# Routing of the previous batch in the dense-and-router stage spread over both token groups of a batch, with PSUM fill numbers and waits renumbered

A Trainium2 kernel in raw Bass, reviewed for correctness before it was run.

## The reference

~~~python
import numpy as np
import jax
import jax.numpy as jnp
def _softmax(x, axis=-1):
    return jax.nn.softmax(x, axis=axis)
def _gelu(x):
    return jax.nn.gelu(x, approximate=True)
def _silu(x):
    return jax.nn.silu(x)
def _sigmoid(x):
    return jax.nn.sigmoid(x)
def _layernorm(x, axis=-1, eps=1e-05):
    m = jnp.mean(x, axis=axis, keepdims=True)
    v = jnp.var(x, axis=axis, keepdims=True)
    return (x - m) / jnp.sqrt(v + eps)
def _scatter_add(tgt, idx, src, axis=0):
    return tgt.at[idx].add(src)
def _segment_sum(src, seg, n):
    return jax.ops.segment_sum(src, seg, n)
kernel_name = 'mk_adaln_d2_jaxref_r4_c106ce'
def setup_inputs(seed: int=0):
    np.random.seed(seed)
    _w = jnp.asarray
    def _L0_attn_setup():
        import math
        import jax, jax.numpy as jnp
        import numpy as np
        N_HEADS = 16
        def _phi(x, rf, m):
            norms_sq = jnp.sum(x * x, axis=-1, keepdims=True)
            proj = jnp.einsum('bhtd,md->bhtm', x, rf)
            scale = jnp.exp(-norms_sq * 0.5) / math.sqrt(m)
            return jnp.concatenate([jnp.cos(proj), jnp.sin(proj)], axis=-1) * scale
        key = jax.random.key(seed)
        ks = jax.random.split(key, 6)
        B, T, D = (2, 1024, 256)
        m, dh = (64, D // N_HEADS)
        x = jax.random.normal(ks[0], (B, T, D), dtype=jnp.float32)
        s = 1.0 / math.sqrt(D)
        wq = jax.random.normal(ks[1], (D, D), dtype=jnp.float32) * s
        wk = jax.random.normal(ks[2], (D, D), dtype=jnp.float32) * s
        wv = jax.random.normal(ks[3], (D, D), dtype=jnp.float32) * s
        wo = jax.random.normal(ks[4], (D, D), dtype=jnp.float32) * s
        rf = jax.random.normal(ks[5], (m, dh), dtype=jnp.float32) / math.sqrt(dh)
        return {'x': x, 'wq': wq, 'wk': wk, 'wv': wv, 'wo': wo, 'rf': rf}
    _L0_attn_in = _L0_attn_setup()
    def _L0_ffn_setup():
        import jax, jax.numpy as jnp
        import numpy as np
        B, S, H = (2, 512, 256)
        E_ROUTED = 8
        TOP_K = 2
        I = 512
        key = jax.random.key(seed)
        ks = jax.random.split(key, 9)
        s = 0.02
        return {'x': jax.random.normal(ks[0], (B, S, H), dtype=jnp.float32), 'shared_gate': jax.random.normal(ks[1], (I, H), dtype=jnp.float32) * s, 'shared_up': jax.random.normal(ks[2], (I, H), dtype=jnp.float32) * s, 'shared_down': jax.random.normal(ks[3], (H, I), dtype=jnp.float32) * s, 'gate_w': jax.random.normal(ks[4], (E_ROUTED, H, I), dtype=jnp.float32) * s, 'up_w': jax.random.normal(ks[5], (E_ROUTED, H, I), dtype=jnp.float32) * s, 'down_w': jax.random.normal(ks[6], (E_ROUTED, I, H), dtype=jnp.float32) * s, 'router_w': jax.random.normal(ks[7], (E_ROUTED, H), dtype=jnp.float32) * s, 'routing_bias': jnp.zeros((E_ROUTED,), dtype=jnp.float32)}
    _L0_ffn_in = _L0_ffn_setup()
    _L0_c = _w((lambda *s: np.random.randn(*s).astype(np.float32) * 0.05)(4, 256))
    _L0_wmod = _w((lambda *s: np.random.randn(*s).astype(np.float32) * 0.05)(256, 6 * 256) * 256 ** (-0.5))
    def _L1_attn_setup():
        import jax, jax.numpy as jnp
        import numpy as np
        B, L, D = (2, 2048, 256)
        key = jax.random.key(seed)
        ks = jax.random.split(key, 6)
        x = jax.random.normal(ks[0], (B, L, D), dtype=jnp.float32)
        mag = jnp.abs(jax.random.normal(ks[1], (D,), dtype=jnp.float32))
        ang = (2.0 * np.pi * jnp.arange(D) / D).astype(jnp.float32)
        phazor_real = mag * jnp.cos(ang)
        phazor_imag = mag * jnp.sin(ang)
        phazor_init_real = jax.random.normal(ks[2], (D,), dtype=jnp.float32)
        phazor_init_imag = jax.random.normal(ks[3], (D,), dtype=jnp.float32)
        last_conv_real = jax.random.normal(ks[4], (D,), dtype=jnp.float32)
        last_conv_imag = jax.random.normal(ks[5], (D,), dtype=jnp.float32)
        return {'x': x, 'phazor_real': phazor_real, 'phazor_imag': phazor_imag, 'phazor_init_real': phazor_init_real, 'phazor_init_imag': phazor_init_imag, 'last_conv_real': last_conv_real, 'last_conv_imag': last_conv_imag}
    _L1_attn_in = _L1_attn_setup()
    def _L1_ffn_setup():
        import jax, jax.numpy as jnp
        import numpy as np
        NUM_EXPERTS = 8
        TOP_K = 2
        CAP_RATIO = 1.25
        INIT_STD = 0.02
        key = jax.random.key(seed)
        k1, k2, k3, k4 = jax.random.split(key, 4)
        B, T, H, F = (4, 512, 256, 1024)
        x = jax.random.normal(k1, (B, T, H), jnp.float32)
        router_w = jax.random.normal(k2, (NUM_EXPERTS, H), jnp.float32) * INIT_STD
        w1 = jax.random.normal(k3, (NUM_EXPERTS, H, F), jnp.float32) * INIT_STD
        w2 = jax.random.normal(k4, (NUM_EXPERTS, F, H), jnp.float32) * INIT_STD
        return {'x': x, 'router_w': router_w, 'w1': w1, 'w2': w2}
    _L1_ffn_in = _L1_ffn_setup()
    _L1_c = _w((lambda *s: np.random.randn(*s).astype(np.float32) * 0.05)(4, 256))
    _L1_wmod = _w((lambda *s: np.random.randn(*s).astype(np.float32) * 0.05)(256, 6 * 256) * 256 ** (-0.5))
    _d = {'L0_attn_x': _L0_attn_in['x'], 'L0_attn_wq': _L0_attn_in['wq'], 'L0_attn_wk': _L0_attn_in['wk'], 'L0_attn_wv': _L0_attn_in['wv'], 'L0_attn_wo': _L0_attn_in['wo'], 'L0_attn_rf': _L0_attn_in['rf'], 'L0_ffn_shared_gate': _L0_ffn_in['shared_gate'], 'L0_ffn_shared_up': _L0_ffn_in['shared_up'], 'L0_ffn_shared_down': _L0_ffn_in['shared_down'], 'L0_ffn_gate_w': _L0_ffn_in['gate_w'], 'L0_ffn_up_w': _L0_ffn_in['up_w'], 'L0_ffn_down_w': _L0_ffn_in['down_w'], 'L0_ffn_router_w': _L0_ffn_in['router_w'], 'L0_ffn_routing_bias': _L0_ffn_in['routing_bias'], 'L0_c': _L0_c, 'L0_wmod': _L0_wmod, 'L1_attn_phazor_real': _L1_attn_in['phazor_real'], 'L1_attn_phazor_imag': _L1_attn_in['phazor_imag'], 'L1_attn_phazor_init_real': _L1_attn_in['phazor_init_real'], 'L1_attn_phazor_init_imag': _L1_attn_in['phazor_init_imag'], 'L1_attn_last_conv_real': _L1_attn_in['last_conv_real'], 'L1_attn_last_conv_imag': _L1_attn_in['last_conv_imag'], 'L1_ffn_router_w': _L1_ffn_in['router_w'], 'L1_ffn_w1': _L1_ffn_in['w1'], 'L1_ffn_w2': _L1_ffn_in['w2'], 'L1_c': _L1_c, 'L1_wmod': _L1_wmod}
    _x0 = _d['L0_attn_x']
    _d['L0_attn_x'] = jax.random.normal(jax.random.fold_in(jax.random.key(seed), 1), (4, 1024, 256), dtype=_x0.dtype)
    del _x0
    return _d
def reference(L0_attn_x, L0_attn_wq, L0_attn_wk, L0_attn_wv, L0_attn_wo, L0_attn_rf, L0_ffn_shared_gate, L0_ffn_shared_up, L0_ffn_shared_down, L0_ffn_gate_w, L0_ffn_up_w, L0_ffn_down_w, L0_ffn_router_w, L0_ffn_routing_bias, L0_c, L0_wmod, L1_attn_phazor_real, L1_attn_phazor_imag, L1_attn_phazor_init_real, L1_attn_phazor_init_imag, L1_attn_last_conv_real, L1_attn_last_conv_imag, L1_ffn_router_w, L1_ffn_w1, L1_ffn_w2, L1_c, L1_wmod):
    def _L0_attn_ref(x, wq, wk, wv, wo, rf):
        import math
        import jax, jax.numpy as jnp
        import numpy as np
        N_HEADS = 16
        def _phi(x, rf, m):
            norms_sq = jnp.sum(x * x, axis=-1, keepdims=True)
            proj = jnp.einsum('bhtd,md->bhtm', x, rf)
            scale = jnp.exp(-norms_sq * 0.5) / math.sqrt(m)
            return jnp.concatenate([jnp.cos(proj), jnp.sin(proj)], axis=-1) * scale
        B, T, D = x.shape
        H = N_HEADS
        Dh = D // H
        m = rf.shape[0]
        def heads(w):
            return (x @ w.T).reshape(B, T, H, Dh).transpose(0, 2, 1, 3)
        Q, K, V = (heads(wq), heads(wk), heads(wv))
        Qf = _phi(Q, rf, m)
        Kf = _phi(K, rf, m)
        KV = jnp.einsum('bhnd,bhnv->bhdv', Kf, V)
        QKV = jnp.einsum('bhnd,bhdv->bhnv', Qf, KV)
        K_sum = jnp.sum(Kf, axis=2)
        Z = jnp.maximum(jnp.einsum('bhnd,bhd->bhn', Qf, K_sum)[..., None], 1e-06)
        out = (QKV / Z).transpose(0, 2, 1, 3).reshape(B, T, D)
        return out @ wo.T
    def _L0_ffn_ref(x, shared_gate, shared_up, shared_down, gate_w, up_w, down_w, router_w, routing_bias):
        import jax, jax.numpy as jnp
        import numpy as np
        B, S, H = (2, 512, 256)
        E_ROUTED = 8
        TOP_K = 2
        I = 512
        b, s, h = x.shape
        shared = jnp.einsum('bsi,hi->bsh', jax.nn.silu(jnp.einsum('bsh,ih->bsi', x, shared_gate)) * jnp.einsum('bsh,ih->bsi', x, shared_up), shared_down)
        logits = jnp.einsum('bsh,eh->bse', x, router_w) + routing_bias
        probs = jax.nn.sigmoid(logits)
        scores, indices = jax.lax.top_k(probs, TOP_K)
        scores = scores / jnp.sum(scores, axis=-1, keepdims=True)
        t = b * s
        xf = x.reshape(t, h)
        idx = indices.reshape(t, TOP_K)
        sc = scores.reshape(t, TOP_K)
        w = jnp.zeros((t, E_ROUTED), dtype=x.dtype)
        w = w.at[jnp.arange(t)[:, None], idx].add(sc)
        g = jax.nn.silu(jnp.einsum('th,ehi->tei', xf, gate_w))
        u = jnp.einsum('th,ehi->tei', xf, up_w)
        combined = jnp.einsum('tei,eih,te->th', g * u, down_w, w)
        return shared + combined.reshape(b, s, h)
    def _L1_attn_ref(x, phazor_real, phazor_imag, phazor_init_real, phazor_init_imag, last_conv_real, last_conv_imag):
        import jax, jax.numpy as jnp
        import numpy as np
        B, L, D = (2, 2048, 256)
        b, length, dim = x.shape
        dtype = x.dtype
        ph = jnp.exp(-(phazor_real * phazor_real + phazor_imag * phazor_imag)) * jnp.exp(1j * jnp.arctan2(phazor_imag, phazor_real))
        prog = jnp.power(ph[None, :], jnp.arange(length)[:, None])
        pinit = phazor_init_real + 1j * phazor_init_imag
        filt = prog * pinit[None, :]
        filt_fft = jnp.fft.fft(filt, n=2 * length, axis=0)
        x_fft = jnp.fft.fft(x.astype(jnp.complex64), n=2 * length, axis=1)
        conv = jnp.fft.ifft(filt_fft[None, :, :] * x_fft, axis=1)[:, :length, :]
        last = (last_conv_real + 1j * last_conv_imag)[None, None, :]
        conv_with_past = conv + last * prog[None, :, :] * ph[None, None, :]
        return conv_with_past.real.astype(dtype)
    def _L1_ffn_ref(x, router_w, w1, w2):
        import jax, jax.numpy as jnp
        import numpy as np
        NUM_EXPERTS = 8
        TOP_K = 2
        CAP_RATIO = 1.25
        INIT_STD = 0.02
        B, T, H = x.shape
        E, K = (NUM_EXPERTS, TOP_K)
        xf = x.reshape(-1, H)
        N = xf.shape[0]
        P = N * K
        capacity = int(CAP_RATio * N * K / E) + 1 if False else int(CAP_RATIO * N * K / E) + 1
        logits = xf @ router_w.T
        probs = jax.nn.softmax(logits, axis=-1)
        k_probs, k_idx = jax.lax.top_k(probs, K)
        k_probs = k_probs / jnp.sum(k_probs, axis=-1, keepdims=True)
        flat_e = k_idx.reshape(-1)
        onehot = jax.nn.one_hot(flat_e, E, dtype=jnp.int32)
        rank = jnp.take_along_axis(jnp.cumsum(onehot, axis=0) - 1, flat_e[:, None], axis=1)[:, 0]
        keep = rank < capacity
        slot = jnp.minimum(rank, capacity - 1)
        token_id = jnp.arange(P) // K
        dispatched = jnp.where(keep[:, None], xf[token_id], 0.0)
        buf = jnp.zeros((E, capacity, H), x.dtype).at[flat_e, slot].add(dispatched)
        h = jax.nn.silu(jnp.einsum('ech,ehf->ecf', buf, w1))
        out_buf = jnp.einsum('ecf,efh->ech', h, w2)
        pair_out = out_buf[flat_e, slot] * keep[:, None].astype(x.dtype)
        combined = jnp.sum(pair_out.reshape(N, K, H) * k_probs[..., None], axis=1)
        return combined.reshape(B, T, H) + x
    x = L0_attn_x
    mod = (_silu(L0_c) @ L0_wmod).reshape(L0_c.shape[0], 6, 1, -1)
    sa, ca, ga, sb, cb, gb = (mod[:, 0], mod[:, 1], mod[:, 2], mod[:, 3], mod[:, 4], mod[:, 5])
    ga = (2 * (ga >= 0) - 1) * jnp.maximum(jnp.abs(ga), 0.25)
    gb = (2 * (gb >= 0) - 1) * jnp.maximum(jnp.abs(gb), 0.25)
    h = _layernorm(x, axis=-1) * (1 + ca) + sa
    x = x + ga * _L0_attn_ref(h, L0_attn_wq, L0_attn_wk, L0_attn_wv, L0_attn_wo, L0_attn_rf)
    h = _layernorm(x, axis=-1) * (1 + cb) + sb
    x = x + gb * _L0_ffn_ref(h, L0_ffn_shared_gate, L0_ffn_shared_up, L0_ffn_shared_down, L0_ffn_gate_w, L0_ffn_up_w, L0_ffn_down_w, L0_ffn_router_w, L0_ffn_routing_bias)
    mod = (_silu(L1_c) @ L1_wmod).reshape(L1_c.shape[0], 6, 1, -1)
    sa, ca, ga, sb, cb, gb = (mod[:, 0], mod[:, 1], mod[:, 2], mod[:, 3], mod[:, 4], mod[:, 5])
    ga = (2 * (ga >= 0) - 1) * jnp.maximum(jnp.abs(ga), 0.25)
    gb = (2 * (gb >= 0) - 1) * jnp.maximum(jnp.abs(gb), 0.25)
    h = _layernorm(x, axis=-1) * (1 + ca) + sa
    x = x + ga * _L1_attn_ref(h, L1_attn_phazor_real, L1_attn_phazor_imag, L1_attn_phazor_init_real, L1_attn_phazor_init_imag, L1_attn_last_conv_real, L1_attn_last_conv_imag)
    h = _layernorm(x, axis=-1) * (1 + cb) + sb
    x = x + gb * _L1_ffn_ref(h, L1_ffn_router_w, L1_ffn_w1, L1_ffn_w2)
    return x
_drawn_inputs = setup_inputs
def setup_inputs(seed=0):
    import zlib
    import numpy as np
    out = dict(_drawn_inputs(seed))
    spreads = {'L0_ffn_routing_bias': (0.0, 0.8)}
    factors = {'L0_attn_wq': 8.0,
     'L0_attn_wk': 2.733,
     'L0_attn_wv': 2.737,
     'L0_attn_wo': 2.788,
     'L0_attn_rf': 8.0,
     'L0_ffn_shared_gate': 8.0,
     'L0_ffn_shared_up': 8.0,
     'L0_ffn_shared_down': 8.0,
     'L0_ffn_gate_w': 8.0,
     'L0_ffn_up_w': 8.0,
     'L0_ffn_down_w': 8.0,
     'L0_ffn_router_w': 8.0,
     'L0_c': 2.766,
     'L1_attn_last_conv_imag': 10.643,
     'L1_ffn_router_w': 5.384,
     'L1_ffn_w1': 4.672,
     'L1_ffn_w2': 4.644,
     'L1_attn_last_conv_real': 6.481}
    for name, (base, spread) in spreads.items():
        noise = np.random.default_rng([zlib.crc32(name.encode()), seed]).standard_normal(out[name].shape)
        drawn = base * np.exp(spread * noise) if base else spread * noise
        out[name] = jnp.asarray(drawn.astype(out[name].dtype))
    for name, factor in factors.items():
        out[name] = (out[name] * factor).astype(out[name].dtype)
    return out
~~~

## The kernel before

This version passed the check below.

Parts that the change does not touch are left out, as marked.

~~~python
import math
from contextlib import ExitStack
import numpy as np
import concourse.bass as bass
from concourse import mybir
F32 = mybir.dt.float32
F32R = mybir.dt.float32r
I32 = mybir.dt.int32
U32 = mybir.dt.uint32
ACT = mybir.ActivationFunctionType
ALU = mybir.AluOpType
AXX = mybir.AxisListType.X
P = 128
BATCH, SEQ, D = 4, 1024, 256
TOK = BATCH * SEQ
NT = TOK // P
TPB = SEQ // P
KD = D // P
G = 512
TPG = G // P
NG = TOK // G
HEADS, DH, FEAT = 16, 16, 64
HPK = P // DH
PAIRS = HEADS // 2
VA = DH + 2
EPS = 1e-5
QN_MAX = 165.0
ROUND = 1.5 * 2.0 ** 23
E = 8
# ... lines 30 to 34 left out
ROUTE_STEPS = (37, 51)
CAP = int(1.25 * TOK * 2 / E) + 1
# ... lines 37 to 39 left out
STATS_STEPS = 19
ZERO = 512
DROP = 1 << 20
SHIFT_A, SCALE_A, GATE_A, SHIFT_B, SCALE_B, GATE_B = range(6)
# ... lines 44 to 53 left out
def build_program(nc, A, out, stop=99):
    ctx = ExitStack()
    with ctx:
        def sb(name, shape, dt=F32, stack=ctx):
            return stack.enter_context(nc.sbuf_tensor(name, shape, dt))
        def sem(name):
            return ctx.enter_context(nc.semaphore(name))
        S = {}
# ... lines 62 to 73 left out
        mod_rows = [nc.dram_tensor(f"mod_rows{l}", (BATCH, 6 * D), F32) for l in range(2)]
        slots0 = nc.dram_tensor("slots0", (E * STRIDE0 + SPARE0 * BLK0, D), F32)
        slots1 = nc.dram_tensor("slots1", (E * SLOTS1, D), F32)
        y0 = nc.dram_tensor("y0", (NB0 * BLK0, D), F32)
        y1 = nc.dram_tensor("y1", (E * SLOTS1, D), F32)
# ... lines 79 to 96 left out
def experts_of(nc, A, env, layer):
    with ExitStack() as st:
        sb = lambda n, s, dt=F32: st.enter_context(nc.sbuf_tensor(f"{n}{layer}", s, dt))
# ... lines 100 to 110 left out
def setup(nc, A, env):
    with ExitStack() as st:
        sb = lambda n, s, dt=F32: st.enter_context(nc.sbuf_tensor(n, s, dt))
        sem = lambda n: st.enter_context(nc.semaphore(n))
# ... lines 115 to 121 left out
        ps = st.enter_context(nc.psum_tensor("mod_ps", [BATCH, 2, 3, 512], F32))
# ... lines 123 to 245 left out
def attention(nc, A, env):
    with ExitStack() as st:
        sb = lambda n, s, dt=F32: st.enter_context(nc.sbuf_tensor("at_" + n, s, dt))
        sem = lambda n: st.enter_context(nc.semaphore("at_" + n))
        bank = lambda n: st.enter_context(nc.psum_tensor("at_" + n, [P, 512], F32))
        x, ident, modb, half_pi = (env[k] for k in ("x", "ident", "modb", "half_pi"))
        NGB = SEQ // G
        HP = PAIRS // KD
# ... lines 254 to 295 left out
        MM_HT, MM_QK, MM_S = KD * NGB, 2 * KD * NGB, 2
        MM_BATCH = MM_HT + MM_QK + MM_S
        MM_RB = MM_BATCH - MM_HT
        DD_V, DD_N, DD_O = TPB // 2, KD * NGB, TPB // 2
        DD_BATCH = DD_V + DD_N + DD_O
        U_K = 2 * TPB
        UNITS = KD * NGB
        U_BATCH = U_K + HP * UNITS
# ... lines 304 to 318 left out
        def _(pool):
# ... lines 320 to 333 left out
            with pool.Fori(0, BATCH) as b:
                for u in range(DD_O):
                    pool.wait_ge(dd_done, b * DD_BATCH + DD_V + DD_N + u + 1 + 2)
                    xx = x[:, bass.ds(b * TPB + 2 * u, 2), :]
                    pool.tensor_tensor(xx, xx, att[:, u % 2], ALU.add).then_inc(x_done, 1)
        @block.tensor
        def _(pe):
# ... lines 341 to 346 left out
            with pe.Fori(0, BATCH) as b:
# ... lines 348 to 352 left out
                def dd_bank():
                    i = df()
                    pe.wait_ge(dd_done, b * DD_BATCH + i)
                    return dd[(i - 1) % 2]
                def project(u):
# ... lines 358 to 413 left out
                for t in range(TPB):
# ... lines 415 to 420 left out
                    if t == 0:
                        pe.wait_ge(dd_done, b * DD_BATCH + DD_V + 2)
                        pe.wait_ge(ks_ready, b + 1)
                    pe.wait_ge(feat_ready, b * U_BATCH + 2 * t + 2 + 2)
# ... lines 425 to 549 left out
        def _(dve):
# ... lines 551 to 553 left out
            def make_h(b, tiles):
                for t in tiles:
                    T = b * TPB + t
# ... lines 557 to 560 left out
            def batch(b, last):
                make_h(b, range(TPG, TPB))
                dve.wait_ge(ks_ready, b + 1)
                for t2 in range(DD_V):
                    dve.wait_ge(dd_ready, b * DD_BATCH + t2 + 1)
                    dve.tensor_tensor(va[:, 2 * t2:2 * t2 + 2],
                                      dd[t2 % 2][:, :].rearrange("p (t h v) -> p t h v", t=2, v=DH),
                                      ks[:, 2 * t2:2 * t2 + 2, 0, :].unsqueeze(3).to_broadcast([P, 2, HEADS, DH]),
                                      ALU.mult).then_inc(dd_done, 1)
                for g in range(NGB):
                    for j in range(KD):
                        u = DD_V + KD * g + j
                        dve.wait_ge(dd_ready, b * DD_BATCH + u + 1)
                        i = dve.tensor_scalar(floor[:, j, g * G:(g + 1) * G], dd[u % 2][:, :], QN_MAX, None, ALU.min)
                        i.then_inc(dd_done, 1)
                        dve.wait_ge(dd_done, b * DD_BATCH + u + 1 + 2)
                        dve.sem_inc(qn_ready, 1)
                def reduce_turns(us):
# ... lines 579 to 595 left out
                def divide(n):
                    N = b * UNITS + n
# ... lines 598 to 602 left out
                def gate_out(g):
                    for t2 in range(TPG // 2):
# ... lines 605 to 607 left out
                        dve.tensor_tensor(att[:, u % 2], dd[u % 2][:, :].rearrange("p (t d) -> p t d", d=D),
                                          modb[:, bass.ds(b, 1), GATE_A, :].to_broadcast([P, 2, D]), ALU.mult
                                          ).then_inc(dd_done, 1)
                reduce_turns(range(U_K))
                unit_turns(0)
# ... lines 613 to 627 left out
def recurrence(nc, A, env):
    with ExitStack() as st:
        sb = lambda n, s, dt=F32: st.enter_context(nc.sbuf_tensor("rc_" + n, s, dt))
        sem = lambda n: st.enter_context(nc.semaphore("rc_" + n))
        bank = lambda n: st.enter_context(nc.psum_tensor("rc_" + n, [P, 512], F32))
# ... lines 633 to 642 left out
        with nc.Block() as block:
# ... lines 644 to 651 left out
            def _(dve):
# ... lines 653 to 656 left out
                def ts(out, in0, s1, s2, op0, op1=None):
                    dve.tensor_scalar(out, in0, s1, s2, op0, *([op1] if op1 is not None else [])).then_inc(tab, 1)
                    dve.wait_ge(tab, n())
                def tt(out, in0, in1, op):
# ... lines 661 to 747 left out
        NGB = SEQ // G
        UB = TPB // 2
        block = st.enter_context(nc.Block())
        @block.gpsimd
        def _(pool):
            pool.sem_inc(x_done, 2)
            with pool.Fori(0, BATCH) as b:
# ... lines 755 to 760 left out
                for u in range(UB):
                    pool.wait_ge(dd_done, b * UB + u + 1 + 2)
                    xx = x[:, bass.ds(b * TPB + 2 * u, 2), :]
                    pool.tensor_tensor(xx, xx, gated[:, u % 2], ALU.add).then_inc(x_done, 1)
        @block.tensor
        def _(pe):
            pe.sem_inc(h_used, TPG)
            with pe.Fori(0, BATCH) as b:
# ... lines 769 to 775 left out
                for u in range(UB):
                    pe.wait_ge(dd_done, b * UB + u + 1)
                    for t in range(2):
                        for k in range(KD):
                            c = (2 * u + t) * P
                            i = pe.transpose(dd[u % 2][:, t * D + k * P:t * D + (k + 1) * P], yT[:, k, c:c + P], ident[:, :])
                    i.then_inc(dd_ready, 1)
        @block.scalar
# ... lines 784 to 790 left out
        def _(dve):
            dve.sem_inc(dd_done, 2)
            with dve.Fori(0, BATCH) as b:
                for t in range(TPB):
                    T = b * TPB + t
# ... lines 796 to 801 left out
                for k in range(KD):
                    decay = rho[:, k:k + 1].to_broadcast([P, SEQ])
                    for i, ready in enumerate((re_ready, im_ready)):
                        dve.wait_ge(ready, b * KD + k + 1)
                        dve.tensor_tensor_scan(r[:, k, i, :], decay, r[:, k, i, :], first[:, i, k:k + 1], ALU.mult, ALU.add
                                               ).then_inc(scanned, 1)
                    dve.wait_ge(scanned, (b * KD + k) * 2 + 2)
# ... lines 809 to 813 left out
                for u in range(UB):
                    dve.wait_ge(dd_ready, b * UB + u + 1)
                    dve.wait_ge(x_done, b * UB + u + 1)
                    dve.tensor_tensor(gated[:, u % 2], dd[u % 2][:, :].rearrange("p (t d) -> p t d", d=D),
                                      modb[:, bass.ds(b, 1), GATE_A, :].to_broadcast([P, 2, D]), ALU.mult
                                      ).then_inc(dd_done, 1)
def dense_and_router(nc, A, env, layer):
    with ExitStack() as st:
        sb = lambda n, s, dt=F32: st.enter_context(nc.sbuf_tensor(f"dn{layer}_" + n, s, dt))
        sem = lambda n: st.enter_context(nc.semaphore(f"dn{layer}_" + n))
        bank = lambda n: st.enter_context(nc.psum_tensor(f"dn{layer}_" + n, [P, 512], F32))
        x, ident, modb, before, ones = (env[k] for k in ("x", "ident", "modb", "before", "ones"))
        weight, put, get = (env[k] for k in ("weight", "put", "get"))
        shared = layer == 0
        STRIDE = STRIDE0 if shared else SLOTS1
        FK = FF0 // P
        WIN, WOUT = 2 * KD * FF0, FK * D
# ... lines 831 to 834 left out
        hT = sb("hT", [P, KD, G])
        if shared:
            raw = sb("raw", [P, WIN + WOUT])
            w_part = sb("w", [P, 2, WIN + WOUT], F32R)
# ... lines 839 to 858 left out
        upp = [bank(f"up{i}") for i in range(2)]
        dd = [bank(f"dd{i}") for i in range(2)]
        w_loaded, h_ready, h_used, h_kept, xs_ready, hT_done = (
            sem("w_loaded"), sem("h_ready"), sem("h_used"), sem("h_kept"), sem("xs_ready"), sem("hT_done"))
        dd_ready, dd_done, x_done = sem("dd_ready"), sem("dd_done"), sem("x_done")
        step, exp_in, exp_done, both_ready, const_ready, routed, sent, logits_ready = (
            sem(k) for k in ("step", "exp_in", "exp_done", "both_ready", "const_ready", "routed", "sent", "logits_ready"))
        if shared:
            w_hi, w_ready, hs_hi, hs_done, gu_ready, silu_ready, a_ready, a_hi, a_done, tabled, padded = (
                sem(k) for k in ("w_hi", "w_ready", "hs_hi", "hs_done", "gu_ready", "silu_ready", "a_ready", "a_hi",
                                 "a_done", "tabled", "padded"))
        block = st.enter_context(nc.Block())
        NGB = SEQ // G
        DDB = NGB * (1 + 2 * shared) + 2
        PASSES = ((0, 0), (0, 1), (1, 0))
        def fills_before(b):
            return 0 if isinstance(b, int) and b == 0 else b * DDB - 2
        def sweep(engine, body):
            body(0, True, False)
# ... lines 878 to 881 left out
        def _(sp):
            if shared:
                for k, lo, hi, n in (("sgT", 0, WIN // 2, FF0), ("suT", WIN // 2, WIN, FF0), ("sdT", WIN, WIN + WOUT, D)):
                    sp.dma_start(raw[:, lo:hi].rearrange("p (k n) -> p k n", n=n), A[k].rearrange("(k p) n -> p k n", p=P)
                                 ).then_inc(w_loaded, 16)
                sp.dma_start(bias[:, :], A["L0_ffn_routing_bias"].rearrange("(o e) -> o e", o=1).to_broadcast([P, E])
                             ).then_inc(w_loaded, 16)
            sp.dma_start(rw[:], A[f"rw{layer}T"].rearrange("(k p) n -> p k n", p=P)).then_inc(w_loaded, 16)
            if shared:
                sp.wait_ge(tabled, 1)
                for e in range(E):
# ... lines 893 to 899 left out
        def _(pool):
            pool.iota(order[:, :], pattern=[[-1, E]], base=E, channel_multiplier=0,
                      allow_small_or_imprecise_dtypes=True).then_inc(const_ready, 1)
            pool.iota(base[:, :], pattern=[[STRIDE, E]], base=0, channel_multiplier=0,
                      allow_small_or_imprecise_dtypes=True).then_inc(const_ready, 1)
            pool.memset(count[:, :], 0.0).then_inc(const_ready, 1)
            if shared:
                pool.wait_ge(w_hi, 1)
                pool.tensor_tensor(w_part[:, 1], raw[:, :], w_part[:, 0].bitcast(F32), ALU.subtract).then_inc(w_ready, 1)
            pool.sem_inc(x_done, 2 if shared else TPG)
            pool.wait_ge(env["zeroed"], 16 * env["zero_dmas"])
            slots = env[f"slots{layer}"].ap()
            def send(b):
                pool.wait_ge(routed, b + 1)
                pool.wait_ge(h_kept, (b + 1) * TPB + TPG)
                for t in range(b * TPB, (b + 1) * TPB):
                    for c in range(2):
                        pool.indirect_dma_start(slots, bass.IndirectOffsetOnAxis(ap=put[:, c, t:t + 1], axis=0),
                                                hall[:, t, :], None, bounds_check=slots.shape[0] - 1,
                                                oob_is_err=False).then_inc(sent, 16)
            def add(b, g):
                gi = b * NGB + g
                if shared:
                    for u in range(2):
                        pool.wait_ge(dd_done, fills_before(b) + 2 + (3 * g + 1 + u + 1) + (2 if b > 0 else 0))
                        xx = x[:, gi * TPG + 2 * u:gi * TPG + 2 * u + 2, :]
                        pool.tensor_tensor(xx, xx, gated[:, u], ALU.add).then_inc(x_done, 1)
                else:
                    for t in range(TPG):
                        T = gi * TPG + t
                        pool.wait_ge(gh_ready, T + 1)
                        pool.tensor_tensor(x[:, T], x[:, T], gh[:, t], ALU.add).then_inc(x_done, 1)
            for b in range(BATCH):
                add(b, 0)
                if b > 0:
                    send(b - 1)
                add(b, 1)
            send(BATCH - 1)
            pool.wait_ge(sent, 16 * 2 * NT)
        @block.tensor
        def _(pe):
            pe.sem_inc(h_used, TPG)
            pe.wait_ge(w_loaded, 16 * (1 + 4 * shared))
            def transposes(gi):
                pe.wait_ge(hs_done if shared else hT_done, gi * KD + KD)
                for t in range(TPG):
                    pe.wait_ge(h_ready, gi * TPG + t + 1)
# ... lines 947 to 957 left out
            def bank_from(b):
                df = counter()
                def dd_bank():
                    i = df()
                    pe.wait_ge(dd_done, fills_before(b) + i)
                    return dd[(i - 1) % 2]
                return dd_bank
            def body(b, first, last):
                dd_bank = bank_from(b)
                for g in range(NGB):
                    gi = b * NGB + g
                    pe.wait_ge(hT_done, gi * KD + 2 * KD)
                    bk = dd_bank()
                    for t in range(TPG):
                        for k in range(KD):
                            i = pe.matmul(bk[:, t * E:(t + 1) * E], hT[:, k, t * P:(t + 1) * P], rw[:, k, :],
                                          start=k == 0, stop=k == KD - 1)
                    i.then_inc(dd_ready, 1)
                    if shared:
                        if first and g == 0:
                            pe.wait_ge(w_ready, 1)
                        pe.wait_ge(hs_done, gi * KD + 2 * KD)
                        for f in range(FK):
                            pe.wait_ge(a_ready, gi * FK + f + 1)
                            for m, bkk in enumerate((gp, upp)):
                                for k in range(KD):
                                    c = (m * KD + k) * FF0 + f * P
                                    for q, (pw, ph) in enumerate(PASSES):
                                        i = pe.matmul(bkk[f % 2][:, :], w_part[:, pw, c:c + P], hs[:, ph, k, :],
                                                      start=k == 0 and q == 0, stop=k == KD - 1 and q == 2)
                            i.then_inc(gu_ready, 1)
                            if g == 0 and f == 1 and not first:
                                ranks(b - 1, dd_bank)
                    if not (last and g == NGB - 1):
                        transposes(gi + 1)
                    if not shared and g == 0 and not first:
                        ranks(b - 1, dd_bank)
                    if shared:
                        for u in range(2):
                            bk = dd_bank()
                            for t in range(2):
                                for k in range(FK):
                                    c = (2 * u + t) * P
                                    if c == 0:
                                        pe.wait_ge(a_done, gi * FK + k + 1)
                                    for q, (pa, pw) in enumerate(PASSES):
                                        i = pe.matmul(bk[:, t * D:(t + 1) * D], aT[:, pa, k, c:c + P],
                                                      w_part[:, pw, WIN + k * D:WIN + (k + 1) * D],
                                                      start=k == 0 and q == 0, stop=k == FK - 1 and q == 2)
                            i.then_inc(dd_ready, 1)
            sweep(pe, body)
            ranks(BATCH - 1, bank_from(BATCH))
        @block.scalar
        def _(act):
            act.sem_inc(h_kept, TPG)
            act.sem_inc(hT_done, KD)
            if shared:
                act.wait_ge(w_loaded, 16 * 5)
                act.activation(w_part[:, 0], raw[:, :], ACT.Copy).then_inc(w_hi, 1)
            def keep(gi):
                for t in range(TPG):
                    T = gi * TPG + t
                    act.wait_ge(h_ready, T + 1)
                    act.activation(row(hall, T), h[:, t], ACT.Copy).then_inc(h_kept, 1)
            def copy_hT(gi):
                act.wait_ge(h_used, (gi + 1) * TPG + TPG)
                for j in range(KD):
                    act.activation(hT[:, j, :], tp[j][:, :], ACT.Copy).then_inc(hT_done, 1)
                if shared:
                    for j in range(KD):
                        act.activation(hs[:, 0, j, :], tp[j][:, :], ACT.Copy).then_inc(hs_hi, 1)
            keep(0)
            copy_hT(0)
            def exponentials(b):
                act.wait_ge(exp_in, b + 1)
                act.activation(prob[:], work[:], ACT.Exp, scale=-1.0 if shared else 1.0).then_inc(exp_done, 1)
            def body(b, first, last):
                for g in range(NGB):
                    gi = b * NGB + g
                    if not shared and g == 0 and not first:
                        exponentials(b - 1)
                    if shared:
                        def round_a(f):
                            act.wait_ge(a_ready, gi * FK + f + 1 + 2)
                            act.activation(aT[:, 0, f, :], a[:, f % 2], ACT.Copy).then_inc(a_hi, 1)
                        for f in range(FK):
                            act.wait_ge(gu_ready, gi * FK + f + 1)
                            act.activation(silu[:, f % 2], gp[f % 2][:, :], ACT.Silu).then_inc(silu_ready, 1)
                            if f > 0:
                                round_a(f - 1)
                            if g == 0 and f == 0 and not first:
                                exponentials(b - 1)
                        round_a(FK - 1)
                    if not (last and g == NGB - 1):
                        keep(gi + 1)
                        copy_hT(gi + 1)
# ... lines 1054 to 1056 left out
        def _(dve):
            if shared:
                dve.sem_inc(a_ready, 2)
                dve.sem_inc(hs_done, KD)
            dve.sem_inc(dd_done, 2)
            dve.sem_inc(step, 1)
            def over_e(ap):
# ... lines 1064 to 1066 left out
            def route(b):
                n = counter()
                tiles = slice(b * TPB, (b + 1) * TPB) if isinstance(b, int) else bass.ds(b * TPB, TPB)
                flat = lambda ap: ap.rearrange("p t e -> p (t e)")
                def done(k=1):
                    dve.wait_ge(step, b * ROUTE_STEPS[layer] + n(k) + 1)
                def probabilities():
                    dve.wait_ge(logits_ready, NGB * (b + 1))
                    dve.wait_ge(step, b * ROUTE_STEPS[layer] + 1)
                    if shared:
                        dve.tensor_tensor(work[:], logits[:], over_t(bias[:, :]), ALU.add).then_inc(exp_in, 1)
                    else:
# ... lines 1079 to 1081 left out
                def normalise():
                    dve.wait_ge(exp_done, b + 1)
                    if shared:
                        dve.tensor_scalar(work[:], prob[:], 1.0, None, ALU.add).then_inc(step, 1)
                        done()
# ... lines 1087 to 1095 left out
                def largest(c, m):
# ... lines 1097 to 1101 left out
                    done()
                    found = choice[:, c, tiles] if shared else pick[:, :]
                    dve.tensor_reduce(found, work[:], AXX, ALU.max).then_inc(step, 1)
                    done()
                    dve.tensor_tensor(m[:], work[:], over_e(found), ALU.is_equal).then_inc(step, 1)
                    done()
                def second():
                    dve.scalar_tensor_tensor(out=flat(prob[:]), in0=flat(m1[:]), scalar=-4.0, in1=flat(prob[:]),
                                             op0=ALU.mult, op1=ALU.add).then_inc(step, 1)
                    done()
                    largest(1, m2)
                    dve.tensor_tensor(both[:], m1[:], m2[:], ALU.add).then_inc(both_ready, 1)
                def shares():
                    dve.tensor_tensor(pick[:, :], best[:, 0], best[:, 1], ALU.add).then_inc(step, 1)
                    done()
                    dve.reciprocal(slot[:, :], pick[:, :]).then_inc(step, 1)
                    done()
                    for c in range(2):
                        dve.tensor_tensor(weight[:, c, tiles], best[:, c], slot[:, :], ALU.mult).then_inc(step, 1)
                    done(2)
                def ranks():
                    F = fills_before(b + 1) + 1
                    if isinstance(b, int) and b == BATCH - 1:
                        F = fills_before(BATCH)
                    lo, hi = (dd[0], dd[1]) if isinstance(b, int) and b == BATCH - 1 else (dd[1], dd[0])
                    dve.wait_ge(dd_ready, F + 2)
                    total = hi[:, 0:TPB * E].rearrange("p (t e) -> p t e", e=E)
                    for e in range(E):
                        dve.tensor_tensor_scan(run[:, :, e], ones[:, 0:TPB], total[:, :, e], count[:, e:e + 1], ALU.mult,
                                               ALU.add).then_inc(step, 1)
                    done(E)
                    dve.tensor_tensor(rank[:], run[:], total, ALU.subtract).then_inc(step, 1)
                    dve.tensor_copy(count[:, :], run[:, TPB - 1, :]).then_inc(step, 1)
                    done(2)
                    dve.tensor_tensor(rank[:], rank[:], lo[:, 0:TPB * E].rearrange("p (t e) -> p t e", e=E), ALU.add
                                      ).then_inc(step, 1)
                    done()
                    dve.sem_inc(dd_done, 2)
                    dve.tensor_tensor(work[:], rank[:], over_t(base[:, :]), ALU.add).then_inc(step, 1)
                    done()
                def slots_of(c, m):
                    dve.tensor_tensor(prob[:], m[:], work[:], ALU.mult).then_inc(step, 1)
                    done()
                    dve.tensor_reduce(slot[:, :], prob[:], AXX, ALU.add).then_inc(step, 1)
                    done()
                    if shared:
                        dve.tensor_copy(sent_to[:, c, tiles], slot[:, :]).then_inc(step, 1)
                        dve.tensor_copy(put[:, c, tiles], slot[:, :]).then_inc(step, 1)
# ... lines 1150 to 1177 left out
            def make_h(gi, batch):
                for t in range(TPG):
                    T = gi * TPG + t
                    dve.wait_ge(h_used, T + 1)
                    dve.wait_ge(h_kept, T + 1)
                    modulate(dve, env, T, h[:, t], xs[:, t % 2], batch, SHIFT_B, SCALE_B, xs_ready, T + 1
                             ).then_inc(h_ready, 1)
                    if not shared:
                        dve.wait_ge(h_ready, T + 1)
                        dve.wait_ge(x_done, T + 1)
# ... lines 1188 to 1190 left out
            make_h(0, 0)
            if shared:
                rest_of_hT(0)
            dve.wait_ge(const_ready, 3)
            if shared:
                dve.wait_ge(w_loaded, 16 * 5)
            def body(b, first, last):
                df = counter()
                pieces = None if first else route(b - 1)
                for g in range(NGB):
                    gi = b * NGB + g
                    if not (last and g == NGB - 1):
                        make_h(gi + 1, b + (g + 1) // NGB)
                    if g == 0 and pieces:
                        pieces[0]()
                        dve.wait_ge(exp_in, b)
                    k = df()
                    dve.wait_ge(dd_ready, fills_before(b) + k)
                    dve.tensor_copy(logits[:, g * TPG:(g + 1) * TPG, :],
                                    dd[(k - 1) % 2][:, 0:TPG * E].rearrange("p (t e) -> p t e", e=E)).then_inc(dd_done, 1)
                    dve.wait_ge(dd_done, fills_before(b) + k + 2)
                    dve.sem_inc(logits_ready, 1)
                    if not shared:
                        if g == 0 and pieces:
                            for piece in pieces[1:]:
                                piece()
                            df(2)
                        continue
                    def rest_of_a(f):
                        dve.wait_ge(a_hi, gi * FK + f + 1)
                        dve.tensor_tensor(aT[:, 1, f, :], a[:, f % 2], aT[:, 0, f, :].bitcast(F32), ALU.subtract
                                          ).then_inc(a_done, 1)
                    for f in range(FK):
                        dve.wait_ge(silu_ready, gi * FK + f + 1)
                        if f >= 2:
                            dve.wait_ge(a_done, gi * FK + f - 1)
                        dve.tensor_tensor(a[:, f % 2], upp[f % 2][:, :], silu[:, f % 2], ALU.mult).then_inc(a_ready, 1)
                        if f > 0:
                            rest_of_a(f - 1)
                        if g == 0 and pieces and f > 0:
                            for piece in ((pieces[1], pieces[2], pieces[3]), (pieces[4], pieces[5]),
                                          (pieces[6], pieces[7]))[f - 1]:
                                piece()
                    if g == 0 and pieces:
                        df(2)
                    rest_of_a(FK - 1)
                    if not (last and g == NGB - 1):
                        rest_of_hT(gi + 1)
                    for u in range(2):
                        k = df()
                        dve.wait_ge(dd_ready, fills_before(b) + k)
                        dve.wait_ge(x_done, gi * 2 + u + 1)
                        dve.tensor_tensor(gated[:, u], dd[(k - 1) % 2][:, :].rearrange("p (t d) -> p t d", d=D),
                                          modb[:, bass.ds(b, 1), GATE_B, :].to_broadcast([P, 2, D]), ALU.mult
                                          ).then_inc(dd_done, 1)
            sweep(dve, body)
            for piece in route(BATCH - 1):
                piece()
            if shared:
                block_table(nc, dve, sb, env, order, base, count, ones, choice, sent_to, step,
                            BATCH * ROUTE_STEPS[0] + 1, tabled)
def block_table(nc, dve, sb, env, order, base, count, ones, choice, sent_to, step, start, tabled):
    need, upto, begin, term = (sb(k, [P, E]) for k in ("need", "upto", "begin", "term"))
    block_id, number, first = (sb(k, [P, NB0]) for k in ("block_id", "number", "first"))
    mine = sb("mine", [P, 2 * NT, E])
    past, within = sb("past", [P, NB0, E]), sb("within", [P, NB0, E])
# ... lines 1257 to 1285 left out
    done()
    dve.tensor_reduce(first[:, :], within[:], AXX, ALU.add).then_inc(step, 1)
    dve.tensor_scalar(number[:, :], past[:, :, E - 1], need[:, 0:1], None, ALU.mult).then_inc(step, 1)
    done(2)
    dve.tensor_tensor(first[:, :], first[:, :], number[:, :], ALU.add).then_inc(step, 1)
    done()
    dve.scalar_tensor_tensor(out=env["first_slot"][0:1, :], in0=block_id[0:1, :], scalar=float(BLK0), in1=first[0:1, :],
                             op0=ALU.mult, op1=ALU.add).then_inc(step, 1)
    dve.scalar_tensor_tensor(out=term[:, :], in0=begin[:, :], scalar=float(BLK0), in1=base[:, :], op0=ALU.mult,
# ... lines 1295 to 1305 left out
def expert_blocks(nc, A, env, layer):
    with ExitStack() as st:
        sb = lambda n, s, dt=F32: st.enter_context(nc.sbuf_tensor(f"ex{layer}_" + n, s, dt))
        sem = lambda n: st.enter_context(nc.semaphore(f"ex{layer}_" + n))
        bank = lambda n: st.enter_context(nc.psum_tensor(f"ex{layer}_" + n, [P, 512], F32))
        ident = env["ident"]
        gated = layer == 0
        FF = FF0 if gated else FF1
        FK = FF // P
        R = P if gated else RT1
        BLK = TPG * R
        NBLK = NB0 if gated else E * NB1
        SAME = 1 if gated else NB1
        NSETS = NBLK // SAME
        AHEAD = 2 if gated else 1
        BODY = 2 * SAME
        LOOPS = (NBLK - AHEAD * SAME) // BODY
        WIN = (1 + gated) * KD * FF
        WOUT = FK * D
        NA = 2 if gated else 4
        SPLIT = 0 if gated else 1
# ... lines 1327 to 1336 left out
        upp = [bank(f"up{i}") for i in range(NA)] if gated else None
        dd = [bank(f"dd{i}") for i in range(2)]
        w_loaded = [sem(f"w_loaded{i}") for i in range(AHEAD)]
        w_hi, w_ready = sem("w_hi"), sem("w_ready")
        rows_loaded = [sem(f"rows_loaded{i}") for i in range(2)]
        y_stored = [sem(f"y_stored{i}") for i in range(2)]
        rows_used, hT_hi, hT_done, gu_ready, silu_ready, a_ready, a_hi, a_done, dd_ready, dd_done = (
            sem(k) for k in ("rows_used", "hT_hi", "hT_done", "gu_ready", "silu_ready", "a_ready", "a_hi", "a_done",
                             "dd_ready", "dd_done"))
        block = st.enter_context(nc.Block())
        src = env[f"slots{layer}"].ap()
        dst = env[f"y{layer}"].ap()
        n_w = 3 if gated else 2
        FREE = 4 * SAME
        PIECES = (slice(0, WIN), slice(WIN, WIN + WOUT))
        PASSES = ((0, 0), (0, 1), (1, 0))
# ... lines 1353 to 1358 left out
        def last(i, s):
            return isinstance(i, int) and i * BODY + s == NBLK - 1
        def next_set(i, s, k=1):
            v = i * 2 + s // SAME + k
            return None if isinstance(v, int) and v >= NSETS else v
        @block.sync
        def _(sp):
            def load_weights(v, buf):
# ... lines 1367 to 1372 left out
                sp.wait_ge(w_ready, v + 1)
                for name, lo, hi in names:
                    sp.dma_start(staging[buf][:, lo:hi].rearrange("p (k n) -> p k n", n=D if lo == WIN else FF),
                                 A[name][bass.ds(e, 1)].rearrange("o (k p) n -> p (o k) n", p=P)
                                 ).then_inc(w_loaded[buf], 16)
            def slots_of(n):
                if not gated:
                    return bass.ds(n * BLK, BLK)
                return bass.ds(sp.value_load(env["first_slot"][0:1, bass.ds(n, 1)], min_val=0,
# ... lines 1382 to 1391 left out
            def body(n, i, s):
# ... lines 1393 to 1395 left out
                if s % SAME == 0 and v is not None:
                    load_weights(v, (s // SAME) % AHEAD)
                sp.wait_ge(dd_done, 2 * n + 2 + 2)
                sp.dma_start(dst[bass.ds(n * BLK, BLK), :].rearrange("(t p) d -> p t d", p=R), ysb[0:R, s % 2]
                             ).then_inc(y_stored[s % 2], 16)
# ... lines 1401 to 1419 left out
        def _(pe):
# ... lines 1421 to 1436 left out
            def body(n, i, s):
# ... lines 1438 to 1451 left out
                for u in range(2):
                    pe.wait_ge(dd_done, 2 * n + u + 1)
                    for t in range(2):
                        for k in range(FK):
# ... lines 1456 to 1503 left out
        def _(dve):
# ... lines 1505 to 1516 left out
            def body(n, i, s):
# ... lines 1518 to 1536 left out
                for u in range(2):
                    dve.wait_ge(dd_ready, 2 * n + u + 1 + FREE)
                    dve.tensor_copy(ysb[0:R, s % 2, 2 * u:2 * u + 2, :],
                                    dd[u][0:R, :].rearrange("p (t d) -> p t d", d=D)).then_inc(dd_done, 1)
            sweep(dve, body)
def combine(nc, A, env, layer, out=None):
    with ExitStack() as st:
        sb = lambda n, s, dt=F32: st.enter_context(nc.sbuf_tensor(f"cb{layer}_" + n, s, dt))
        sem = lambda n: st.enter_context(nc.semaphore(f"cb{layer}_" + n))
        x, modb, weight, get = (env[k] for k in ("x", "modb", "weight", "get"))
        NBUF = 4
# ... lines 1548 to 1574 left out
def store_x(nc, env, out):
    with ExitStack() as st:
        stored = st.enter_context(nc.semaphore("stored"))
# ... lines 1578 to 1583 left out
_PLAIN = ["L0_attn_x", "L0_wmod", "L1_wmod", "L0_ffn_gate_w", "L0_ffn_up_w", "L0_ffn_down_w", "L0_ffn_routing_bias",
          "L1_ffn_w1", "L1_ffn_w2"]
_TRANSPOSED = {"ct0": "L0_c", "ct1": "L1_c", "wqT": "L0_attn_wq", "wkT": "L0_attn_wk", "wvT": "L0_attn_wv",
               "woT": "L0_attn_wo", "rfT": "L0_attn_rf", "sgT": "L0_ffn_shared_gate", "suT": "L0_ffn_shared_up",
               "sdT": "L0_ffn_shared_down", "rw0T": "L0_ffn_router_w", "rw1T": "L1_ffn_router_w"}
_COLUMNS = ["L1_attn_phazor_real", "L1_attn_phazor_imag", "L1_attn_phazor_init_real", "L1_attn_phazor_init_imag",
# ... lines 1590 to 1596 left out
def kernel(**inputs):
# ... lines 1598 to 1601 left out
    A = {k: nc.dram_tensor(k, v.shape, mybir.dt.from_np(v.dtype), kind="ExternalInput").ap() for k, v in arrays.items()}
    out = nc.dram_tensor("out", (BATCH, SEQ, D), F32, kind="ExternalOutput").ap()
# ... lines 1604 to 1606 left out
~~~

## The change

While batch b runs its dense work, the router for batch b-1 runs in the gaps. The change spreads those pieces over both groups of the batch instead of packing them into the first one. Probabilities, the two picks and the shares stay in group 0; ranks and slots move to group 1. The rank matmuls on the tensor engine move with them, and the `dd` fill numbers, bank order and Pool waits are recounted to match.

~~~diff
--- before.py
+++ after.py
@@ -920,9 +920,9 @@
             def add(b, g):
                 gi = b * NGB + g
                 if shared:
                     for u in range(2):
-                        pool.wait_ge(dd_done, fills_before(b) + 2 + (3 * g + 1 + u + 1) + (2 if b > 0 else 0))
+                        pool.wait_ge(dd_done, fills_before(b) + 2 + (3 * g + 1 + u + 1) + (2 if b > 0 and g == NGB - 1 else 0))
                         xx = x[:, gi * TPG + 2 * u:gi * TPG + 2 * u + 2, :]
                         pool.tensor_tensor(xx, xx, gated[:, u], ALU.add).then_inc(x_done, 1)
                 else:
                     for t in range(TPG):
@@ -985,13 +985,13 @@
                                     for q, (pw, ph) in enumerate(PASSES):
                                         i = pe.matmul(bkk[f % 2][:, :], w_part[:, pw, c:c + P], hs[:, ph, k, :],
                                                       start=k == 0 and q == 0, stop=k == KD - 1 and q == 2)
                             i.then_inc(gu_ready, 1)
-                            if g == 0 and f == 1 and not first:
+                            if g == NGB - 1 and f == 0 and not first:
                                 ranks(b - 1, dd_bank)
                     if not (last and g == NGB - 1):
                         transposes(gi + 1)
-                    if not shared and g == 0 and not first:
+                    if not shared and g == NGB - 1 and not first:
                         ranks(b - 1, dd_bank)
                     if shared:
                         for u in range(2):
                             bk = dd_bank()
@@ -1119,12 +1119,10 @@
                     for c in range(2):
                         dve.tensor_tensor(weight[:, c, tiles], best[:, c], slot[:, :], ALU.mult).then_inc(step, 1)
                     done(2)
                 def ranks():
-                    F = fills_before(b + 1) + 1
-                    if isinstance(b, int) and b == BATCH - 1:
-                        F = fills_before(BATCH)
-                    lo, hi = (dd[0], dd[1]) if isinstance(b, int) and b == BATCH - 1 else (dd[1], dd[0])
+                    F = fills_before(b + 1) + (0 if isinstance(b, int) and b == BATCH - 1 else NGB + 2 * shared)
+                    lo, hi = dd
                     dve.wait_ge(dd_ready, F + 2)
                     total = hi[:, 0:TPB * E].rearrange("p (t e) -> p t e", e=E)
                     for e in range(E):
                         dve.tensor_tensor_scan(run[:, :, e], ones[:, 0:TPB], total[:, :, e], count[:, e:e + 1], ALU.mult,
@@ -1210,12 +1208,13 @@
                                     dd[(k - 1) % 2][:, 0:TPG * E].rearrange("p (t e) -> p t e", e=E)).then_inc(dd_done, 1)
                     dve.wait_ge(dd_done, fills_before(b) + k + 2)
                     dve.sem_inc(logits_ready, 1)
                     if not shared:
-                        if g == 0 and pieces:
-                            for piece in pieces[1:]:
+                        if pieces:
+                            for piece in (pieces[1:5], pieces[5:])[g]:
                                 piece()
-                            df(2)
+                            if g == NGB - 1:
+                                df(2)
                         continue
                     def rest_of_a(f):
                         dve.wait_ge(a_hi, gi * FK + f + 1)
                         dve.tensor_tensor(aT[:, 1, f, :], a[:, f % 2], aT[:, 0, f, :].bitcast(F32), ALU.subtract
@@ -1226,13 +1225,13 @@
                             dve.wait_ge(a_done, gi * FK + f - 1)
                         dve.tensor_tensor(a[:, f % 2], upp[f % 2][:, :], silu[:, f % 2], ALU.mult).then_inc(a_ready, 1)
                         if f > 0:
                             rest_of_a(f - 1)
-                        if g == 0 and pieces and f > 0:
-                            for piece in ((pieces[1], pieces[2], pieces[3]), (pieces[4], pieces[5]),
-                                          (pieces[6], pieces[7]))[f - 1]:
+                        if pieces and f > 0:
+                            for piece in ((pieces[1:3], pieces[3:4], pieces[4:5]), (pieces[5:6], pieces[6:7], pieces[7:8])
+                                          )[g][f - 1]:
                                 piece()
-                    if g == 0 and pieces:
+                    if g == NGB - 1 and pieces:
                         df(2)
                     rest_of_a(FK - 1)
                     if not (last and g == NGB - 1):
                         rest_of_hT(gi + 1)
~~~

## The check

The check is the build for the chip, then a run in the instruction-level simulator with its race detector on. The run must end, and the outputs must be finite and agree with the reference within bounds. The ways it can end:

A. it passes
B. a data race: two accesses to the same memory (SBUF, PSUM or DRAM) that nothing orders, a PSUM bank conflict among them
C. a semaphore race: a wait that different increments can meet, or an increment or clear that is not ordered with a wait and can change what the wait sees
D. deadlock or hang: instructions wait on each other for ever, whether the build finds the cycle, the simulator stops, or the run times out
E. NaN or inf turns up in an output or on the way
F. wrong values: finite, but they differ from the reference by more than the check allows
G. a read of memory that was never written or still holds another tile's data, or an access out of bounds
H. the build refuses the kernel: no space, an operand or instruction that the hardware rules do not allow, or a check of the builder such as low-precision accumulation
I. the chip stops the program with an error

## The review, before the run

Constants: `NGB` = 2, `TPG` = 4, `TPB` = 8. `DDB` is 8 for layer 0 and 4 for layer 1. The hidden lines are taken to give eight pieces, with ranks as `pieces[5]` and `routed` raised after the slots. The slots feed `put`, which `send` reads.

**Fill numbers, layer 0 (safe).** For b > 0 PE now fills as follows:
- Group 0: logits 1, outputs 2 and 3.
- Group 1: logits 4, ranks 5 and 6, outputs 7 and 8.

DVE's `df` gives 1, 2, 3, 4, then `df(2)`, then 7, 8. Ranks wait for `F + 2` = fills_before + 6. Fill 5 is `dd[0]` and fill 6 is `dd[1]`, so `lo, hi = dd` is right. Pool's group 1 wait gives 5 + 2 = 7 and then 8; group 0 gives 2 and 3.

**Fill numbers, layer 1 (safe).** The logits are fills 1 and 2 and the ranks are 3 and 4, so `F` = fills_before + 2 is right. The tail `route(BATCH - 1)` uses fills 1 and 2 after `fills_before(4)`, also `dd[0]`, `dd[1]`.

**PSUM and `dd_done` (safe).** PE's next fill of a rank bank waits for `dve.sem_inc(dd_done, 2)`. That increment follows a `done()` covering the last read of `lo`. The earlier logits increment has already been waited for.

**Shared scratch (safe).** `work`, `prob`, `m1`, `m2`, `both` and `slot` keep their order on DVE, with the same `step` counts. The next `probabilities` waits for every step of the previous route. The visible parts of the moved pieces do not read `logits`.

**Layer 0 progress (safe).** PE issues ranks after f = 0 of group 1. `both_ready` came in group 0, and the banks need only fills 3 and 4 drained. Pool runs `add(b, 0)`, `send(b - 1)`, `add(b, 1)`. DVE's group 1 outputs need only `add(b, 0)`. Layer 0's `make_h` does not wait on `x_done`.

**Layer 1 progress (least trust).** Here `make_h` also does `dve.wait_ge(x_done, T + 1)`, because the four `gh` slots are reused. Pool starts with `pool.sem_inc(x_done, 2 if shared else TPG)`, that is 4. Its order is unchanged: `add(b, 0)`, then `send(b - 1)`, then `add(b, 1)`. `send` begins with `pool.wait_ge(routed, b + 1)`.

Take b = 1:
- Pool has finished `add(0,0)`, `add(0,1)` and `add(1,0)`. So `x_done` = 4 + 12 = 16.
- Pool enters `send(0)` and waits for `routed >= 1`. Tile 12, the first of `add(1,1)`, stands behind that wait.
- DVE in group 1 has gi = 3 and first calls `make_h(gi + 1, ...)`, tiles 16 to 19. Tile 16 waits for `x_done >= 17`, which needs tile 12's add.
- `routed` for batch 0 now comes from `pieces[5:]` in group 1, which DVE issues after that `make_h`.

DVE waits for Pool and Pool waits for DVE. PE joins the cycle. In layer 1 it calls `transposes(gi + 1)` before `ranks(b - 1, dd_bank)`. The transposes need `h_ready` for tiles 17 to 19, which DVE never produces. So the rank sums that `routed` depends on cannot be made either.

In the old order all of `pieces[1:]` ran in group 0. `routed` rose there, Pool sent and ran `add(1,1)`, and `x_done` could reach 17 before group 1's `make_h`. Group 0's own call needs at most 16, which `add(1,0)` supplies. The last batch skips the group 1 `make_h`, but b = 1 already stops. Nothing else increments `x_done` or lets Pool pass `send`.

Layer 0 shows no earlier race or wrong index, so the first failure should be the stop in layer 1.

A 3%, B 2%, C 2%, D 89%, E 0%, F 2%, G 1%, H 1%, I 0%.

Forecast: D

## The result

The version deadlocked.

~~~text
DeadlockException: Deadlock detected!
simulate(): machine quiescent with 9 timeline(s) still parked — deadlock:
  core 0 I-13805: parked on SemWait { wait: SyncWait { sync_type: semaphore, id: 213, ant_name: Some("dn1_h_ready"), wait_mode: sem_ge_reg, wait_value: None, wait_reg: Some("Activation_tmp_8467") }, receive_overhead_ns: 4 }
  core 0 I-13825: parked on SemWait { wait: SyncWait { sync_type: semaphore, id: 220, ant_name: Some("dn1_x_done"), wait_mode: sem_ge_reg, wait_value: None, wait_reg: Some("DVE_tmp_8860") }, receive_overhead_ns: 11 }
  core 0 I-7906: parked on SemWait { wait: SyncWait { sync_type: semaphore, id: 226, ant_name: Some("dn1_routed"), wait_mode: sem_ge_imm, wait_value: Some(1), wait_reg: None }, receive_overhead_ns: 8 }
  core 0 I-8292: parked on DeviceAcquire { device: Engine { engine: PE, component: WAIT_STAGE }, role: OTHER, parts: DeviceParts { mask: 65535, mode: 0 } }
  core 0 I-8292: parked on SemWait { wait: SyncWait { sync_type: semaphore, id: 213, ant_name: Some("dn1_h_ready"), wait_mode: sem_ge_reg, wait_value: None, wait_reg: Some("PE_tmp_8289") }, receive_overhead_ns: 29 }
  core 0 I-8293: parked on DeviceAcquire { device: Engine { engine: PE, component: WAIT_STAGE }, role: OTHER, parts: DeviceParts { mask: 65535, mode: 0 } }
  core 0 I-8295: parked on DeviceAcquire { device: Engine { engine: PE, component: WAIT_STAGE }, role: OTHER, parts: DeviceParts { mask: 65535, mode: 0 } }
  core 0 I-9328: parked on SemWait { wait: SyncWait { sync_type: semaphore, id: 97, ant_name: Some("barrier_Pool_Activation_PE_DVE_SP_release"), wait_mode: sem_ge_imm, wait_value: Some(1), wait_reg: None }, receive_overhead_ns: 0 }
  Core 0: PL waits for DVE, DVE waits for PL.
  The program has branches, so an instruction said to be still to come may never run.
  Core 0: PL is stuck at I-7906 (EventSemaphore, just before kernel.py:917): dn1_routed (Sem226) is 0 and must be >= 1. DVE I-9078 (EventSemaphore, just after kernel.py:1163) would add 1, but comes 86 instructions after I-13825, where DVE is stuck; 2 more instructions would add to it.
  Core 0: DVE is stuck at I-13825 (FusedRegOps, just before kernel.py:1186): dn1_x_done (Sem220) is 16 and must be >= 17. PL I-7956 (TensorTensor, kernel.py:931) would add 1, but comes 33 instructions after I-7906, where PL is stuck; 19 more instructions would add to it.
[cut]
~~~

## The repair

A later version passed the same check. Against the failing version:

~~~diff
--- before.py
+++ after.py
@@ -924,22 +924,22 @@
                         pool.wait_ge(dd_done, fills_before(b) + 2 + (3 * g + 1 + u + 1) + (2 if b > 0 and g == NGB - 1 else 0))
                         xx = x[:, gi * TPG + 2 * u:gi * TPG + 2 * u + 2, :]
                         pool.tensor_tensor(xx, xx, gated[:, u], ALU.add).then_inc(x_done, 1)
                 else:
                     for t in range(TPG):
                         T = gi * TPG + t
                         pool.wait_ge(gh_ready, T + 1)
                         pool.tensor_tensor(x[:, T], x[:, T], gh[:, t], ALU.add).then_inc(x_done, 1)
             for b in range(BATCH):
-                add(b, 0)
-                if b > 0:
-                    send(b - 1)
-                add(b, 1)
+                for g in range(NGB):
+                    add(b, g)
+                    if b > 0 and g == (0 if shared else NGB - 1):
+                        send(b - 1)
             send(BATCH - 1)
             pool.wait_ge(sent, 16 * 2 * NT)
         @block.tensor
         def _(pe):
             pe.sem_inc(h_used, TPG)
             pe.wait_ge(w_loaded, 16 * (1 + 4 * shared))
             def transposes(gi):
                 pe.wait_ge(hs_done if shared else hT_done, gi * KD + KD)
                 for t in range(TPG):
~~~

## Why

**The fault.** The change moves layer 1's rank and slot pieces from group 0 to group 1 of the batch, and leaves Pool's program order alone. The new DVE line is `for piece in (pieces[1:5], pieces[5:])[g]:`. Pool still runs `add(b, 0)`, then `send(b - 1)`, then `add(b, 1)`. `send` opens with `pool.wait_ge(routed, b + 1)`, and `routed` for batch `b - 1` is now raised only in group 1 of batch `b`.

In layer 1 `make_h` also contains `dve.wait_ge(x_done, T + 1)`, because the `gh` tiles are used again. In each group but the last of all, DVE calls `make_h(gi + 1, ...)` before that group's pieces.

**The order of events, with b = 1.**

- Pool starts `x_done` at `TPG` = 4. It has added tiles 0 to 7 in batch 0 and tiles 8 to 11 in `add(1, 0)`, so `x_done` is 4 + 12 = 16. It then stands in `send(0)` at `routed >= 1`. Behind it in code order comes `add(1, 1)`, whose first tile is 12.
- DVE is in group 1, gi = 3, in `make_h(4, ...)`. Tile 16 needs `x_done >= 17`, which only the add of tile 12 gives. Behind this wait in code order come `pieces[5:]`, which raise `routed` for batch 0.

So Pool waits for an increment that lies after DVE's stuck wait, and DVE waits for one that lies after Pool's.

The message agrees number for number. `dn1_routed` "is 0 and must be >= 1" and `dn1_x_done` "is 16 and must be >= 17". The missing add, at kernel.py:931, lies 33 instructions after Pool's wait. It and "19 more instructions" make 20, which is tiles 12 to 31. The `routed` increment lies 86 instructions after DVE's wait.

PE and Activation are parked on `dn1_h_ready`. By the code, DVE has raised it for tile 16 before the `x_done` wait, so tile 17 is the next one missing. They are held up by the stop and are not in the two-engine cycle that the tool names. PE does add a second dependence: it runs `transposes(gi + 1)` before `ranks(b - 1, dd_bank)`. Moving only DVE's pieces ahead of `make_h` in group 1 would therefore leave DVE waiting for rank sums that PE cannot reach (not run).

**Why the old order worked.** All of `pieces[1:]` ran in group 0, after `make_h(3, ...)`. That call covers tiles 12 to 15 and needs `x_done` of at most 16, which `add(1, 0)` supplies. `routed` then rose with no need of group 1, so Pool could send and go on to `add(1, 1)`, which gives the 17 that group 1's `make_h` waits for.

**The repair.** The loop `for g in range(NGB):` with `if b > 0 and g == (0 if shared else NGB - 1):` puts layer 1's `send(b - 1)` after both adds. With b = 1, Pool adds tiles 12 to 15 first. Their `gh` was made in group 0, so nothing of group 1 is needed. `x_done` reaches 20, tiles 16 to 19 pass their waits of 17 to 20, and DVE reaches the pieces and raises `routed`. Pool then sends and goes on to `add(2, 0)`.

This cures the cycle and does not hide it: no wait or increment is removed, and the `x_done` guard stays. For layer 0 the condition gives the same order as before, so that half only keeps behaviour. Layer 0's `make_h` has no `x_done` wait in the visible code.

The renumbered fills, the `lo, hi = dd` choice, the moved PE `ranks` and the Pool wait on `dd_done` are unchanged in the passing version. Apart from the second dependence that PE's order adds, they had no part in the fault.

**Not settled.** The printed message is cut and gives no values for the `h_ready` waits; those above are counted from the code. What the later send costs in time is not shown.

## On a chip

It would hang there too, on every run, since Pool and DVE each follow their own instruction stream in order and the code shows no other source for either missing increment. The Trainium skill's page "Debugging Trainium Hangs" names an unsatisfiable set of semaphore waits as a cause of kernel hangs; the cycle itself rests on the code and the simulator, and no chip run is shown.

## The review in hindsight

The review was right, and its cause is the one in the message. The deciding step was putting real numbers on one trip: "`x_done` = 4 + 12 = 16", set against "Tile 16 waits for `x_done >= 17`, which needs tile 12's add". It then placed each missing increment after the other engine's stuck wait: tile 12's add "stands behind that wait", and `routed` comes from `pieces[5:]`, "which DVE issues after that `make_h`".

It also asked what differs between the layers. Layer 0 has no `x_done` wait in `make_h`, and its group 1 outputs need only `add(b, 0)`, so the same Pool order is harmless there. It checked why the old order had worked, which showed that the move itself made the fault.

"PE joins the cycle" holds as a dependence, since the rank sums stand behind the transposes. The tool's cycle is Pool and DVE alone, with PE parked as a consequence. The parts called safe, the fill numbers and bank order, stayed unchanged in the version that passed.

## What to carry to other kernels

When work that raises a semaphore is moved later on one engine, find every engine that waits for it and list what stands behind that wait in its program. If a wait that now comes before the moved work needs an increment from behind it, the two engines lock; a chain through a third engine can close the same cycle. Count one middle trip with real values, separately for each variant that shares the code, because a guard on buffer reuse present in only one variant can close the cycle there. Here the cure was to reorder the waiting engine, with every guard kept.
